# Two-layer adaLN transformer: rotary attention, top-2 MoE, gated attention, GELU feed-forward

A Trainium2 kernel in raw Bass, and a series of changes to it. Each change is traced through the code, then its result is given.

The kernel runs eight batches through four pipeline stages, P, A, B and C, and `LAG` makes stage s work on batch `i - LAG[s]` in iteration i of `walk`. Each engine traces its own steps in the sequence `ORDER`: an unrolled prologue, a `Fori` loop in which all four stages are live, and an unrolled epilogue. A setup part first loads constants, splits weights into high and low parts and computes the adaLN modulation rows, which are counted on `s_c`, `s_sv`, `s_sa`, `s_sg` and `s_sx`. After that, every step increments a named semaphore, and `after` waits for `b * PER_BATCH[name] + k`. `bank_waits` derives, from the step sequence, which earlier use of a shared PSUM bank such as `m0` or `m1` must have finished.

## The inputs

The reference program's inputs, by name, type and shape:

~~~text
L0_attn_x: float32 [8, 512, 128]
L0_attn_w_qkv: float32 [384, 128]
L0_attn_w_out: float32 [128, 128]
L0_ffn_gate_kernel: float32 [128, 8]
L0_ffn_w0_kernel: float32 [8, 128, 256]
L0_ffn_w1_kernel: float32 [8, 128, 256]
L0_ffn_wo_kernel: float32 [8, 256, 128]
L0_c: float32 [8, 128]
L0_wmod: float32 [128, 768]
L1_attn_ln_g: float32 [128]
L1_attn_ln_b: float32 [128]
L1_attn_W_hidden: float32 [128, 512]
L1_attn_b_hidden: float32 [512]
L1_attn_W_qk: float32 [128, 256]
L1_attn_b_qk: float32 [256]
L1_attn_os_gamma: float32 [2, 256]
L1_attn_os_beta: float32 [2, 256]
L1_attn_W_out: float32 [256, 128]
L1_attn_b_out: float32 [128]
L1_ffn_w1: float32 [8, 128, 512]
L1_ffn_b1: float32 [8, 512]
L1_ffn_w2: float32 [8, 512, 128]
L1_ffn_b2: float32 [8, 128]
L1_c: float32 [8, 128]
L1_wmod: float32 [128, 768]
~~~

## The kernel

This version passes the check below. Parts that the changes do not touch are left out, as marked.

~~~python
import numpy as np
import concourse.bass as bass
from concourse import mybir
from contextlib import ExitStack
NB, S, D = 8, 512, 128
P = 128
NT = S // P
HEADS, HD = 16, 8
GH = 4
GROUPS = HEADS // GH
PARTS = 3
STACK = HD * PARTS * PARTS
NEX, HID = 8, 256
HALVES = HID // P
UNITS = NEX * HALVES
QK = 256
HCH = 4
FCH = 4
EPS = 1e-5
GELU_C, GELU_A = 0.7978845608028654, 0.044715
LAG = {"P": -1, "A": 0, "B": 1, "C": 2}
def step_order():
    at = []
    def put(time, stage, step, *args):
        at.append((time, len(at), stage, step, args))
# ... lines 26 to 102 left out
ORDER = step_order()
# ... lines 104 to 117 left out
PER_BATCH = {
# ... lines 119 to 134 left out
def adaln_two_layers(nc, a, out):
    dt = mybir.dt
    f32, f32r, bf16, u32 = dt.float32, dt.float32r, dt.bfloat16, dt.uint32
    ALU = mybir.AluOpType
    ACT = mybir.ActivationFunctionType
    AX = mybir.AxisListType.X
    ctx = ExitStack()
    with ctx:
        used = []
        def sb(name, shape, dtype=f32):
            used.append((name, int(np.prod(shape[1:])) * (2 if dtype == bf16 else 4)))
            return ctx.enter_context(nc.sbuf_tensor(name, shape, dtype))
        def bank(name):
            return ctx.enter_context(nc.psum_tensor(name, [P, 512], f32))
        sig = {name: ctx.enter_context(nc.semaphore(name)) for name in PER_BATCH}
        def after(eng, name, b, k):
            value = b * PER_BATCH[name] + k
            if isinstance(value, int) and value <= 0:
                return
            eng.wait_ge(sig[name], value)
        def after_all(eng, *waits):
            counts = [(sig[name], b * PER_BATCH[name] + k) for name, b, k in waits]
            counts = [(s, v if isinstance(v, int) else eng.to_reg(v)) for s, v in counts
                      if not isinstance(v, int) or v > 0]
            eng.wait_ge(s_c, 16 * N_CONST)
            for s, v in counts:
                eng.wait_ge(s, v)
        mod_d = nc.dram_tensor("mod_d", [2, NB, 6 * D], f32).ap()
        parts_d = nc.dram_tensor("parts_d", [2, HEADS, HD, PARTS, PARTS, S], bf16).ap()
# ... lines 164 to 185 left out
        rot1, rot2, rem = sb("rot1", [P, S]), sb("rot2", [P, S]), sb("rem", [P, S])
        parts = sb("parts", [P, PARTS, S], bf16)
        vtok = sb("vtok", [P, NT, D])
        qs, ks = sb("qs", [STACK + PARTS, HEADS, S], bf16), sb("ks", [STACK + PARTS, HEADS, S], bf16)
        vaug = sb("vaug", [P, NT, HEADS, 32])
        probs = sb("probs", [P, 2, GH, S])
        ga, wog = sb("ga", [P, D]), sb("wog", [P, D])
        negmax, mrem = sb("negmax", [P, 2, 16]), sb("mrem", [P, 16])
        mpart = sb("mpart", [P, PARTS, 16], bf16)
        mrow = sb("mrow", [PARTS * 16, P], bf16)
        pvs, rsum, otok, x1 = sb("pvs", [P, S]), sb("rsum", [P, 16]), sb("otok", [P, NT, D]), sb("x1", [P, NT, D])
        oT = pvs
# ... lines 198 to 200 left out
        bmod, gb0 = sb("bmod", [P, 2]), sb("gb0", [P, D])
        logits, top, topi = sb("logits", [P, NT, NEX]), sb("top", [P, NT, 8]), sb("topi", [P, NT, 8], u32)
        pick = sb("pick", [P, 6, NT, NEX])
        pw = sb("pw", [P, 5, NT, 1])
        th, uu = sb("th", [P, S]), sb("uu", [P, S])
# ... lines 206 to 232 left out
        s_c = ctx.enter_context(nc.semaphore("constants_loaded"))
        s_sx = ctx.enter_context(nc.semaphore("setup_pe"))
        s_sv = ctx.enter_context(nc.semaphore("setup_vector"))
        s_sa = ctx.enter_context(nc.semaphore("setup_scalar"))
        s_sg = ctx.enter_context(nc.semaphore("setup_gpsimd"))
        s_md = ctx.enter_context(nc.semaphore("mod_stored"))
        s_ones = ctx.enter_context(nc.semaphore("ones_rows_loaded"))
# ... lines 240 to 242 left out
        raw_h = otok[:, :, :].rearrange("p t d -> p (t d)")
        rawc = [acc[:, 0, 0:NB], acc[:, 1, 0:NB]]
        tanc = [acc[:, 2, 0:NB], acc[:, 3, 0:NB]]
        silc = [acc[:, 0, 64:64 + NB], acc[:, 1, 64:64 + NB]]
        wmod = [kq[:, 0, :, :].rearrange("p t n -> p (t n)")[:, 0:6 * D],
                kq[:, 1, :, :].rearrange("p t n -> p (t n)")[:, 0:6 * D]]
        mu_f = mu[:, :, :].rearrange("p a s -> p (a s)")
        modr = [mu_f[0:NB, L * 2 * S:L * 2 * S + 6 * D] for L in range(2)]
        modt = [uu[0:NB, 0:2 * D], th[0:NB, 0:2 * D]]
        wqT, w2T = x2, hc
        x_d = a["L0_attn_x"].rearrange("b (t p) d -> b p t d", p=P)
        out_d = out.rearrange("b (t p) d -> b p t d", p=P)
        block = ctx.enter_context(nc.Block())
        def walk(eng, do):
            def iteration(i, live):
                at = {s: i - LAG[s] for s in live}
                for stage, step, args in ORDER:
                    if stage in live and (stage, step) in do:
                        do[stage, step](at[stage], *args)
            def alive(i):
                return [s for s in LAG if 0 <= i - LAG[s] < NB]
            first = max(LAG.values()) + 1
            last = NB + min(LAG.values())
            for i in range(min(LAG.values()), first):
                iteration(i, alive(i))
            with eng.Fori(first, last) as i:
                iteration(i, list(LAG))
            for i in range(last, NB + max(LAG.values())):
                iteration(i, alive(i))
        def bank_waits(uses, b, stage, step, *args):
            waits = []
            seq = [(s, n, g) for s, n, g in ORDER if (s, n) in uses]
            at = seq.index((stage, step, args))
            i = b + LAG[stage]
            before = seq[:at]
            if not isinstance(i, int):
                live = [before[-1]] if before else []
            else:
                live = [u for u in before if 0 <= i - LAG[u[0]] < NB][-1:]
            for s, n, g in live:
                name, count = uses[s, n]
                waits.append((name, i - LAG[s], count(*g)))
            if not live:
                for s in {u[0] for u in seq}:
                    prior = [u for u in seq if u[0] == s][-1]
                    name, count = uses[s, prior[1]]
                    pb = i - 1 - LAG[s]
                    if isinstance(pb, int) and not 0 <= pb < NB:
                        if pb < 0:
                            continue
                        pb = NB - 1
                    waits.append((name, pb, count(*prior[2])))
            return waits
        def bank_free(eng, uses, b, stage, step, *args):
            for wait in bank_waits(uses, b, stage, step, *args):
                after(eng, *wait)
        def mm3(out_ap, w_hi, w_lo, x_hi, x_lo):
            nc.tensor.matmul(out_ap, w_lo, x_hi, start=True, stop=False)
            nc.tensor.matmul(out_ap, w_hi, x_lo, start=False, stop=False)
            return nc.tensor.matmul(out_ap, w_hi, x_hi, start=False, stop=True)
        def as_f32(ap):
            return ap.bitcast(f32)
        @block.sync
        def _(sp):
            count = [0]
            def const(dst, src, **kw):
                sp.dma_start(dst, src, **kw).then_inc(s_c, 16)
                count[0] += 1
            for L in range(2):
                with nc.allow_non_contiguous_dma("column forms of small vectors"):
                    const(rawc[L], a[f"L{L}_c"].rearrange("b d -> d b"), allow_slow_non_contiguous=True)
                const(wmod[L], a[f"L{L}_wmod"])
            const(ident[:, :], a["ident"])
            const(identb[:, :], a["identb"])
            rows = a["L0_attn_w_qkv"].rearrange("(h c d) i -> c h d i", c=3, d=HD)
            for c in range(3):
                const(raw_qkv[:, c, :], rows[c])
            const(raw_qkv[:, 3, :], a["L0_attn_w_out"])
            const(cosT[:, :], a["cosT"])
            const(sinT[:, :], a["sinT"])
            const(nhalf[:, :], a["nhalf"])
            const(iota8[:, :], a["iota8"])
            const(raw0.rearrange("p (e h) -> p e h", e=NEX), a["L0_ffn_w0_kernel"].rearrange("e p h -> p e h"))
            const(raw1.rearrange("p (e h) -> p e h", e=NEX), a["L0_ffn_w1_kernel"].rearrange("e p h -> p e h"))
            const(eo[:, :, :, :], a["L0_ffn_wo_kernel"].rearrange("e (f p) d -> p e f d", p=P))
            const(gate_w[:, :], a["L0_ffn_gate_kernel"])
            const(raw_h, a["L1_attn_W_hidden"])
            const(wqk[:, :], a["L1_attn_W_qk"])
            const(bh[:, :], a["L1_attn_b_hidden"].rearrange("(c p) -> p c", p=P), allow_slow_non_contiguous=True)
            row = lambda name: a[name].rearrange("(o n) -> o n", o=1)
            const(bqk[:, :], row("L1_attn_b_qk").to_broadcast([P, QK]))
            for n in range(2):
                const(gam[:, n, :], a["L1_attn_os_gamma"][n:n + 1, :].to_broadcast([P, QK]))
                const(bet[:, n, :], a["L1_attn_os_beta"][n:n + 1, :].to_broadcast([P, QK]))
            const(ln_gb[:, 0:1], a["L1_attn_ln_g"].rearrange("(p o) -> p o", o=1))
            const(ln_gb[:, 1:2], a["L1_attn_ln_b"].rearrange("(p o) -> p o", o=1))
            const(wout[:, :, :], a["L1_attn_W_out"].rearrange("(c p) d -> p c d", p=P))
            const(bout[:, :], row("L1_attn_b_out").to_broadcast([P, D]))
            assert count[0] == N_CONST, count[0]
            sp.dma_start(ks[STACK:STACK + PARTS, :, :], a["ones"]).then_inc(s_ones, 16)
            for L in range(2):
                sp.wait_ge(s_sv, SV_MOD[L])
                sp.dma_start(mod_d[L], modr[L]).then_inc(s_md, 16)
            sp.wait_ge(s_md, 32)
            sp.wait_ge(s_sv, SV_END)
            sp.wait_ge(s_sa, SA_END)
            sp.wait_ge(s_sg, SG_END)
            sp.wait_ge(s_sx, SX_END)
            def mod_cols(L, b, n):
                return mod_d[L, b, n * D:(n + 2) * D].rearrange("(n d) -> d n", d=D)
            def mod_row(L, b, n):
                return mod_d[L, b, n * D:(n + 1) * D].rearrange("(o d) -> o d", o=1).to_broadcast([P, D])
            def p_load(b):
                after_all(sp, ("p_xn", b - 1, 1))
                sp.dma_start(xp[:, :, :], x_d[b]).then_inc(sig["p_in"], 16)
                after_all(sp, ("p_hT", b - 1, 1))
                sp.dma_start(pmod[:, :], mod_cols(0, b, 0), allow_slow_non_contiguous=True)\
                    .then_inc(sig["p_in"], 16)
            def p_store(b, which):
                after_all(sp, ("p_part2", b, which + 1))
                if which == 1:
                    for n in range(PARTS):
                        sp.dma_start(parts_d[1].rearrange("h d a b s -> (h d) a b s")[:, :, n, :],
                                     parts[:, :, :]).then_inc(sig["p_stored1"], 16)
                    return
                after_all(sp, *((f"p_stack{g}", b - 1, 32) for g in range(GROUPS)))
                sp.dma_start(parts_d[0].rearrange("h d a b s -> (h d) a b s"),
                             parts[:, :, :].unsqueeze(1).to_broadcast([P, PARTS, PARTS, S]))\
                    .then_inc(sig["p_stored0"], 16)
            def p_stack(b, g):
                after_all(sp, ("p_stored0", b, 16), ("p_stored1", b, 16 * PARTS), ("a_sef", b - 1, 16 * (g + 1)))
                for n, dst in enumerate((qs, ks)):
                    sp.dma_start(dst[0:STACK, GH * g:GH * (g + 1), :],
                                 parts_d[n, GH * g:GH * (g + 1)].rearrange("h d a b s -> (d a b) h s"))\
                        .then_inc(sig[f"p_stack{g}"], 16)
            def a_load(b):
                after_all(sp, ("a_wog", b - 1, 1))
                sp.dma_start(ga[:, :], mod_row(0, b, 2)).then_inc(sig["a_in"], 16)
            def mrow_out(b, g):
                after_all(sp, ("a_mrow", b, g + 1))
                for n in range(PARTS):
                    sp.dma_start(qs[STACK + n:STACK + n + 1, GH * g:GH * (g + 1), :]
                                 .rearrange("o h (t s) -> o (h t) s", s=P),
                                 mrow[16 * n:16 * n + 16, :]).then_inc(sig["a_row"], 16)
# ... lines 387 to 407 left out
            def c_outp(b):
                after_all(sp, ("c_out", b, 1))
                sp.dma_start(out_d[b], yout[:, :, :]).then_inc(sig["c_stored"], 16)
            walk(sp, {("P", "load"): p_load, ("P", "store"): p_store, ("P", "stack"): p_stack,
                      ("P", "mrow"): mrow_out, ("A", "load"): a_load, ("A", "mrow"): mrow_out,
                      ("B", "load"): b_load, ("C", "load"): c_load, ("C", "outp"): c_outp})
            sp.wait_ge(sig["c_stored"], 16 * NB)
        @block.tensor
        def _(pe):
            pe.wait_ge(s_c, 16 * N_CONST)
            for n in range(4):
                last = nc.tensor.transpose(m0[:, n * P:(n + 1) * P], raw_qkv[:, n, :], ident[:, :])
            last.then_inc(s_sx, 1)
            pe.wait_ge(s_sv, SV_SILU)
            for L in range(2):
                for half in range(2):
                    dst = (w0p, w1p, se[0], se[1])[2 * L + half]
                    last = nc.tensor.matmul(dst[0:NB, 0:3 * D], silc[L], wmod[L][:, half * 3 * D:(half + 1) * 3 * D],
                                            start=True, stop=True)
            last.then_inc(s_sx, 1)
            pe.wait_ge(s_sv, SV_END)
            pe.wait_ge(s_sa, SA_END)
            pe.wait_ge(s_sg, SG_END)
            pe.wait_ge(s_ones, 16)
            def transposes(bank_ap, src, name, wait, uses, *step):
                def run(b, *g):
                    after(pe, wait[0], b, wait[1] + (g[0] if g else 0))
                    bank_free(pe, uses, b, *step, *g)
                    for t in range(NT):
                        last = nc.tensor.transpose(bank_ap[:, t * P:(t + 1) * P], src[:, t, :], ident[:, :])
                    last.then_inc(sig[name], 1)
                return run
            p_xT = transposes(m1, xpn, "p_xT", ("p_xn", 1), M1_USES, "P", "xT")
            b_xT = transposes(m0, xbn, "b_xT", ("b_xn", 1), M0_USES, "B", "xT")
            c_xT = transposes(m1, xcn, "c_xT", ("c_xn2", 1), M1_USES, "C", "xT")
            c_xT3 = transposes(m1, xcn, "c_xT3", ("c_xn3", 1), M1_USES, "C", "xT3")
            oT_t = transposes(m0, otok, "a_oT", ("a_o", GROUPS), M0_USES, "B", "oT")
            pvs4 = pvs[:, :].rearrange("p (t q) -> p t q", t=NT)
            def proj(b, n):
                after(pe, "p_lo", b, 1)
                bank_free(pe, M1_USES, b, "P", "proj", n)
                mm3(m1[:, :], wp_hi[:, n, :], wp_lo[:, n, :], hp_hi[:, :], hp_lo[:, :]).then_inc(sig["p_proj"], 1)
            def v(b):
                bank_free(pe, M1_USES, b, "P", "v")
                for t in range(NT):
                    at = slice(t * P, (t + 1) * P)
                    last = mm3(m1[:, at], hp_hi[:, at], hp_lo[:, at], wp_hi[:, 4, :], wp_lo[:, 4, :])
                last.then_inc(sig["p_v"], 1)
            def smax(b, g, n):
# ... lines 457 to 459 left out
                after(pe, "a_max", b, 16 * g + n)
                nc.tensor.matmul(sm[:, :], qs[0:STACK, h, t * P:(t + 1) * P], ks[0:STACK, h, :],
                                 start=True, stop=True).then_inc(sig["a_smf"], 1)
            def mT(stage):
                def run(b, g):
                    after_all(pe, ("a_mp", b, 4 * (g + 1)), *bank_waits(M0_USES, b, stage, "mT", g))
                    nc.tensor.transpose(m0[0:PARTS * 16, 0:P // 2].bitcast(bf16),
                                        mpart[:, :, :].rearrange("p n c -> p (n c)"),
                                        identb[:, :]).then_inc(sig["a_mT"], 1)
                return run
            def sexp(b, g, kt, j):
                n = 16 * g + 4 * kt + j
                if n % 16 == 0:
                    after(pe, "a_row", b, 16 * PARTS * (g + 1))
                after(pe, "a_exp", b, max(n - 1, 0))
                h = GH * g + j
                nc.tensor.matmul(se[n % 2][:, :], ks[:, h, kt * P:(kt + 1) * P], qs[:, h, :],
                                 start=True, stop=True).then_inc(sig["a_sef"], 1)
            def pvm(b, g, kt):
# ... lines 479 to 486 left out
            def pvT(stage, step):
                def run(b, *g):
                    n = g[0] if g else GROUPS - 1
                    after(pe, "a_pvs", b, n + 1)
                    bank_free(pe, M0_USES, b, stage, step, *g)
                    for t in range(NT):
                        last = nc.tensor.transpose(m0[:, t * P:(t + 1) * P], pvs4[:, t, :], ident[:, :])
                    last.then_inc(sig["a_pvT"], 1)
                return run
# ... lines 496 to 503 left out
            def gate(b):
                after(pe, "b_hT", b, 1)
                bank_free(pe, M0_USES, b, "B", "gate")
                for t in range(NT):
                    last = nc.tensor.matmul(m0[:, t * NEX:(t + 1) * NEX], hb[:, t * P:(t + 1) * P], gate_w[:, :],
                                            start=True, stop=True)
                last.then_inc(sig["b_gate"], 1)
            def unit(b, u):
                if u == 0:
                    after(pe, "b_lo", b, 1)
                at = slice(u * P, (u + 1) * P)
                after(pe, "b_u", b, u)
                mm3(w0p[:, :], e0_hi[:, at], e0_lo[:, at], hb_hi[:, :], hb_lo[:, :]).then_inc(sig["b_w0"], 1)
                after(pe, "b_mu", b, u)
                mm3(w1p[:, :], e1_hi[:, at], e1_lo[:, at], hb_hi[:, :], hb_lo[:, :]).then_inc(sig["b_w1"], 1)
            def down(b, e):
# ... lines 520 to 534 left out
            def hid(b, c):
                after(pe, "c_lo", b, 1)
                bank_free(pe, M1_USES, b, "C", "hid", c)
                at = slice(c * P, (c + 1) * P)
                mm3(m1[:, :], wh_hi[:, at], wh_lo[:, at], n_hi[:, :], n_lo[:, :]).then_inc(sig["c_hp"], 1)
# ... lines 540 to 580 left out
        def _(act):
            act.wait_ge(s_c, 16 * N_CONST)
            for L in range(2):
                nc.scalar.activation(tanc[L], rawc[L], ACT.Tanh, scale=0.5).then_inc(s_sa, 1)
# ... lines 585 to 588 left out
            for n in range(2):
                nc.scalar.activation(gam[:, n, :], gam[:, n, :], ACT.Copy, scale=0.5).then_inc(s_sa, 1)
            act.wait_ge(s_sv, SV_END)
            act.wait_ge(s_sg, SG_END)
            act.wait_ge(s_sx, SX_END)
            def copy_in(name, src, dst, wait, free):
                def run(b):
                    after(act, wait, b, 1)
                    after(act, free, b - 1, 1)
                    nc.scalar.activation(dst, src, ACT.Copy).then_inc(sig[name], 1)
                return run
            def modulate(name, src, dst, mod, wait, free):
                shift, scale = mod
                def run(b):
                    after(act, wait, b, 1)
                    after(act, *free(b))
                    nc.scalar.activation(dst, src, ACT.Identity, bias=shift, scale=scale).then_inc(sig[name], 1)
                return run
            def mrow_in(b, g):
                after(act, "a_mT", b, g + 1)
                after(act, "a_row", b, 16 * PARTS * g)
                nc.scalar.activation(mrow[:, :], m0[0:PARTS * 16, 0:P // 2].bitcast(bf16), ACT.Copy)\
                    .then_inc(sig["a_mrow"], 1)
            def exp(b, g, kt, j):
                n = 16 * g + 4 * kt + j
                after(act, "a_sef", b, n + 1)
                if j == 0:
                    after(act, "a_pv", b, max(4 * g + kt - 1, 0))
                nc.scalar.activation(probs[:, kt % 2, j, :], se[n % 2][:, :], ACT.Exp).then_inc(sig["a_exp"], 1)
            def pvcopy(b, g=GROUPS - 1):
                after(act, "a_pv", b, NT * (g + 1))
                after(act, "a_pvT", b, g)
                nc.scalar.activation(pvs[:, :], pv[:, :], ACT.Copy).then_inc(sig["a_pvs"], 1)
            def vcopy_out(b):
                after(act, "p_v", b, 1)
                after(act, "a_vc", b - 1, 1)
                nc.scalar.activation(vtok[:, :, :].rearrange("p t d -> p (t d)"), m1[:, :], ACT.Copy)\
                    .then_inc(sig["p_vn"], 1)
            def route(b):
                after(act, "b_dif", b, 1)
                nc.scalar.activation(pw[:, 1, :, :], pw[:, 0, :, :], ACT.Exp).then_inc(sig["b_e2"], 1)
            def unit(b, u):
                after(act, "b_w0", b, u + 1)
                after(act, "b_u", b, u)
                nc.scalar.activation(th[:, :], w0p[:, :], ACT.Tanh, scale=0.5).then_inc(sig["b_tanh"], 1)
            def qkt(b, p):
                after(act, "c_qz", b, p + 1)
                after(act, "c_qs", b, p)
                nc.scalar.activation(qt[:, :, :], qz[:, :, :], ACT.Tanh, scale=0.5).then_inc(sig["c_qt"], 1)
# ... lines 638 to 653 left out
            def up(b, c):
                after(act, "c_up", b, c + 1)
                after(act, "c_gl", b, c)
                nc.scalar.activation(uz[:, :], m1[:, :], ACT.Identity, bias=b1[:, c:c + 1]).then_inc(sig["c_uz"], 1)
                nc.scalar.activation(u2[:, :], m1[:, :], ACT.Square, bias=b1[:, c:c + 1]).then_inc(sig["c_u2"], 1)
            def upg(b, c):
                after(act, "c_ub", b, c + 1)
                after(act, "c_wo", b, 1)
                nc.scalar.activation(ut[:, :], u2[:, :], ACT.Tanh, scale=GELU_C).then_inc(sig["c_ut"], 1)
# ... lines 663 to 671 left out
                ("C", "nT"): modulate("c_nT", m1[:, :], nt, (ln_gb[:, 1:2], ln_gb[:, 0:1]), "c_xT",
                                      lambda b: ("c_xT", b, 1)),
                ("C", "nT3"): modulate("c_nT3", m1[:, :], nt, (cmod[:, 0:1], cmod[:, 1:2]), "c_xT3",
                                       lambda b: ("c_in", b, 112)),
                ("C", "qkz"): qkt, ("C", "hid"): hid, ("C", "simexp"): simexp, ("C", "up"): up, ("C", "upg"): upg})
        @block.vector
        def _(dve):
            V = nc.vector
            done = [0]
            def link(ins):
                ins.then_inc(s_sv, 1)
                done[0] += 1
                dve.wait_ge(s_sv, done[0])
            link(V.memset(vaug[:, :, :, :], 0.0))
            link(V.memset(vaug[:, :, :, HD:HD + 1], 1.0))
            dve.wait_ge(s_c, 16 * N_CONST)
            dve.wait_ge(s_sa, 2)
            for L in range(2):
                link(V.scalar_tensor_tensor(out=tanc[L], in0=tanc[L], scalar=1.0, in1=rawc[L], op0=ALU.add,
                                            op1=ALU.mult))
                link(V.tensor_scalar(silc[L], tanc[L], 0.5, None, ALU.mult))
            assert done[0] == SV_SILU
            dve.wait_ge(s_sx, 1)
            link(V.tensor_copy(wqT[:, :, :].rearrange("p n c -> p (n c)"), m0[:, :]))
            link(V.tensor_copy(wo0T[:, :], wqT[:, 3, :]))
            for n in range(2):
                pair = wqT[:, n, :].rearrange("p (i two) -> p i two", two=2)
                turned = w2T[:, n, :].rearrange("p (i two) -> p i two", two=2)
                link(V.tensor_scalar(turned[:, :, 0:1], pair[:, :, 1:2], -1.0, None, ALU.mult))
                link(V.tensor_copy(turned[:, :, 1:2], pair[:, :, 0:1]))
            for n, src in enumerate((wqT[:, 0, :], w2T[:, 0, :], wqT[:, 1, :], w2T[:, 1, :], wqT[:, 2, :])):
                link(V.tensor_copy(wp_hi[:, n, :], src))
                link(V.tensor_tensor(wp_lo[:, n, :], src, as_f32(wp_hi[:, n, :]), ALU.subtract))
            dve.wait_ge(s_sx, 2)
            for L in range(2):
                r, t = modr[L], modt[L]
                for half in range(2):
                    link(V.tensor_copy(r[:, half * 3 * D:(half + 1) * 3 * D],
                                       (w0p, w1p, se[0], se[1])[2 * L + half][0:NB, 0:3 * D]))
                for n in (1, 4):
                    link(V.tensor_scalar(r[:, n * D:(n + 1) * D], r[:, n * D:(n + 1) * D], 1.0, None, ALU.add))
                for n in (2, 5):
                    gt, sg = r[:, n * D:(n + 1) * D], t[:, 0:D]
                    mg = t[:, D:2 * D]
                    link(V.tensor_scalar(sg, gt, 0.0, 2.0, ALU.is_ge, ALU.mult))
                    link(V.tensor_scalar(sg, sg, -1.0, None, ALU.add))
                    link(V.tensor_scalar(mg, gt, -1.0, None, ALU.mult))
                    link(V.tensor_tensor(mg, mg, gt, ALU.max))
                    link(V.tensor_scalar(mg, mg, 0.25, None, ALU.max))
                    link(V.tensor_tensor(gt, mg, sg, ALU.mult))
                assert done[0] == SV_MOD[L], (L, done[0])
            dve.wait_ge(s_sa, SA_END)
            link(V.tensor_tensor(wh_lo[:, :], raw_h, as_f32(wh_hi[:, :]), ALU.subtract))
            link(V.tensor_tensor(e0_lo[:, :], raw0, as_f32(e0_hi[:, :]), ALU.subtract))
            assert done[0] == SV_END, done[0]
            dve.wait_ge(s_sg, SG_END)
            dve.wait_ge(s_md, 32)
            def norm_stats(key, src, wait, name):
                def run(b):
                    for w in wait:
                        after(dve, w[0], b, w[1])
                    for t in range(NT):
                        last = V.bn_stats(stats[key][:, t, :], src[:, t, :])
                    last.then_inc(sig[name + "s"], 1)
                    after_all(dve, (name + "s", b, 1))
                    for t in range(NT):
                        last = V.bn_aggr(mv[key][:, t, :], stats[key][:, t, :])
                    last.then_inc(sig[name], 1)
                return run
            def normalise(key, src, dst, wait, name, free):
                def run(b):
                    after(dve, wait, b, 1)
                    after(dve, *free(b))
                    for t in range(NT):
                        last = V.tensor_scalar(dst[:, t, :], src[:, t, :], mv[key][:, t, 0:1], rstd[key][:, t:t + 1],
                                               ALU.subtract, ALU.mult)
                    last.then_inc(sig[name], 1)
# ... lines 749 to 755 left out
            def smax(b, g, n):
                after(dve, "a_smf", b, 16 * g + n + 1)
                if n == 0:
                    after(dve, "a_mp", b, max(4 * (g - 1), 0))
                V.tensor_reduce(negmax[:, g % 2, n:n + 1], sm[:, :], AX, ALU.max, negate=True)\
                    .then_inc(sig["a_max"], 1)
            def mparts(b, g):
# ... lines 763 to 783 left out
            def over_t(row):
                return row.unsqueeze(1).to_broadcast([P, NT, D])
            def bank_t(b_):
                return b_[:, :].rearrange("p (t d) -> p t d", t=NT)
            def do_x1(b):
                after(dve, "a_y", b, 1)
                after(dve, "a_xin", b, 16)
                V.tensor_tensor(x1[:, :, :], bank_t(m0), x1[:, :, :], ALU.add).then_inc(sig["a_x1"], 1)
            def do_wog(b):
                after(dve, "a_in", b, 16)
                after(dve, "a_y", b - 1, 1)
                V.tensor_tensor(wog[:, :], wo0T[:, :], ga[:, :], ALU.mult).then_inc(sig["a_wog"], 1)
            def do_logits(b):
                after(dve, "b_gate", b, 1)
                V.tensor_copy(logits[:, :, :].rearrange("p t n -> p (t n)"), m0[:, 0:NT * NEX])\
                    .then_inc(sig["b_lg"], 1)
            def do_top(b):
                after_all(dve, ("b_lg", b, 1))
                for t in range(NT):
                    last = V.max(top[:, t, :], logits[:, t, :])
                last.then_inc(sig["b_tops"], 1)
                after_all(dve, ("b_tops", b, 1))
                for t in range(NT):
                    last = V.max_index(topi[:, t, :], top[:, t, :], logits[:, t, :])
                last.then_inc(sig["b_top"], 1)
                V.tensor_tensor(pw[:, 0, :, :], top[:, :, 1:2], top[:, :, 0:1], ALU.subtract)\
                    .then_inc(sig["b_dif"], 1)
            def do_weights(b):
                n = [0]
                def link_b(ins):
                    ins.then_inc(sig["b_route"], 1)
                    n[0] += 1
                    after(dve, "b_route", b, n[0])
                bc = lambda ap: ap.to_broadcast([P, NT, NEX])
                after(dve, "b_e2", b, 1)
                after(dve, "b_top", b, 1)
                after(dve, "b_acc", b - 1, NEX)
                link_b(V.tensor_scalar(pw[:, 2, :, :], pw[:, 1, :, :], 1.0, 2.0, ALU.add, ALU.mult))
                link_b(V.reciprocal(pw[:, 3, :, :], pw[:, 2, :, :]))
                V.tensor_tensor(pw[:, 4, :, :], pw[:, 3, :, :], pw[:, 1, :, :], ALU.mult)
                io = iota8[:, :].unsqueeze(1).to_broadcast([P, NT, NEX])
                link_b(V.tensor_copy(pick[:, 4, :, :], topi[:, :, :]))
                V.tensor_tensor(pick[:, 0, :, :], io, bc(pick[:, 4, :, 0:1]), ALU.is_equal)
                link_b(V.tensor_tensor(pick[:, 1, :, :], io, bc(pick[:, 4, :, 1:2]), ALU.is_equal))
                V.tensor_tensor(pick[:, 2, :, :], pick[:, 0, :, :], bc(pw[:, 3, :, :]), ALU.mult)\
                    .then_inc(sig["b_route"], 1)
                V.tensor_tensor(pick[:, 3, :, :], pick[:, 1, :, :], bc(pw[:, 4, :, :]), ALU.mult)\
                    .then_inc(sig["b_route"], 1)
                n[0] += 2
                after(dve, "b_route", b, n[0])
                link_b(V.tensor_tensor(pick[:, 5, :, :], pick[:, 2, :, :], pick[:, 3, :, :], ALU.add))
            def unit(b, u):
                after(dve, "b_tanh", b, u + 1)
                after(dve, "b_mu", b, u)
                V.scalar_tensor_tensor(out=uu[:, :], in0=th[:, :], scalar=1.0, in1=w0p[:, :],
                                       op0=ALU.add, op1=ALU.mult).then_inc(sig["b_u"], 1)
                after(dve, "b_w1", b, u + 1)
                after(dve, "b_u", b, u + 1)
                after(dve, "b_down", b, max(u // 2 - 1, 0))
                V.tensor_tensor(mu[:, u % 4, :], uu[:, :], w1p[:, :], ALU.mult).then_inc(sig["b_mu"], 1)
            def down(b, e):
                after(dve, "b_down", b, e + 1)
                if e == 0:
                    after(dve, "b_route", b, 7)
                else:
                    after(dve, "b_acc", b, e)
                for t in range(NT):
                    w, got = pick[:, 5, t, e:e + 1], m0[:, t * D:(t + 1) * D]
                    if e == 0:
                        last = V.tensor_scalar(acc[:, t, :], got, w, None, ALU.mult)
# ... lines 854 to 857 left out
            def do_x2(b):
                after(dve, "b_acc", b, NEX)
                after(dve, "b_in", b, 32)
                V.tensor_tensor(acc[:, :, :], acc[:, :, :], over_t(gb0[:, :]), ALU.mult).then_inc(sig["b_t"], 1)
# ... lines 862 to 871 left out
            def qks(b, p):
                after(dve, "c_qt", b, p + 1)
                V.scalar_tensor_tensor(out=qz[:, :, :], in0=qt[:, :, :], scalar=1.0, in1=qz[:, :, :], op0=ALU.add,
                                       op1=ALU.mult).then_inc(sig["c_qs"], 1)
# ... lines 876 to 886 left out
            def simmax(b):
                after(dve, "c_sim", b, 1)
                V.tensor_reduce(cst[:, 0, :], m1[:, :].rearrange("p (n c) -> p n c", n=2), AX, ALU.max, negate=True)\
                    .then_inc(sig["c_nm"], 1)
                after(dve, "c_nm", b, 1)
# ... lines 892 to 905 left out
            def res(b):
                after(dve, "c_o", b, 1)
                after(dve, "c_lo", b, 1)
                after(dve, "c_qk", b, 2)
                V.tensor_tensor(tc[:, :, :], bank_t(m1), over_t(bout[:, :]), ALU.add).then_inc(sig["c_o1"], 1)
            def upa(b, c):
                after(dve, "c_u2", b, c + 1)
                V.tensor_scalar(u2[:, :], u2[:, :], GELU_A, 1.0, ALU.mult, ALU.add).then_inc(sig["c_ua"], 1)
            def upg(b, c):
                after(dve, "c_ut", b, c + 1)
                V.scalar_tensor_tensor(out=gl[:, c, :], in0=ut[:, :], scalar=1.0, in1=uz[:, :], op0=ALU.add,
                                       op1=ALU.mult).then_inc(sig["c_gl"], 1)
            def fin(b):
                after(dve, "c_dn", b, 1)
                V.scalar_tensor_tensor(out=tc[:, :, :], in0=bank_t(m1), scalar=0.5, in1=over_t(b2[:, :]),
                                       op0=ALU.mult, op1=ALU.add).then_inc(sig["c_y1"], 1)
# ... lines 922 to 940 left out
        def _(pool):
            G = nc.gpsimd
            pool.wait_ge(s_c, 16 * N_CONST)
            pool.wait_ge(s_sa, 4)
            G.tensor_tensor(e1_lo[:, :], raw1, as_f32(e1_hi[:, :]), ALU.subtract).then_inc(s_sg, 1)
            pool.wait_ge(s_sv, SV_END)
            pool.wait_ge(s_sa, SA_END)
            pool.wait_ge(s_sx, SX_END)
            def deviation(key, wait, eps, name):
                def run(b):
                    after_all(pool, (wait, b, 1))
                    G.tensor_scalar(rstd[key][:, :].unsqueeze(2), mv[key][:, :, 1:2], EPS, None, ALU.add)\
                        .then_inc(sig[eps], 1)
                    after(pool, eps, b, 1)
                    G.tensor_tensor(rstd[key][:, :], rstd[key][:, :], nhalf[:, :], ALU.pow).then_inc(sig[name], 1)
                return run
            def upper(src, dst, wait, name, free):
                def run(b):
                    after_all(pool, (wait(b)), (free(b)))
                    G.tensor_copy(dst[:, :], src).then_inc(sig[name], 1)
                return run
            def lower(src, hi_, dst, wait, name):
                def run(b):
                    after(pool, wait, b, 1)
                    G.tensor_tensor(dst[:, :], src, as_f32(hi_[:, :]), ALU.subtract).then_inc(sig[name], 1)
                return run
            def split(b, n):
                dst = parts
                after(pool, "p_rot", b, 2 * n + 2)
                if n == 1:
                    after(pool, "p_stored0", b, 16)
                else:
                    after(pool, "p_stored1", b - 1, 16 * PARTS)
                G.tensor_tensor(rem[:, :], rot1[:, :], rot2[:, :], ALU.add).then_inc(sig["p_sum"], 1)
                after_all(pool, ("p_sum", b, n + 1))
# ... lines 976 to 982 left out
            def vcopy(b):
                after_all(pool, ("p_vn", b, 1), ("a_pv", b - 1, 16))
                G.tensor_copy(vaug[:, :, :, 0:HD], vtok[:, :, :].rearrange("p t (h d) -> p t h d", h=HEADS))\
                    .then_inc(sig["a_vc"], 1)
            def over_t(row):
                return row.unsqueeze(1).to_broadcast([P, NT, D])
# ... lines 989 to 1016 left out
            def upa(b, c):
                after(pool, "c_ua", b, c + 1)
                after(pool, "c_uz", b, c + 1)
                G.tensor_tensor(u2[:, :], u2[:, :], uz[:, :], ALU.mult).then_inc(sig["c_ub"], 1)
            def fin(b):
                after(pool, "c_y1", b, 1)
                G.tensor_tensor(tc[:, :, :], tc[:, :, :], over_t(cgb[:, :]), ALU.mult).then_inc(sig["c_yg"], 1)
                after(pool, "c_yg", b, 1)
                G.tensor_tensor(yout[:, :, :], tc[:, :, :], x3[:, :, :], ALU.add).then_inc(sig["c_out"], 1)
            walk(pool, {
                ("P", "rstd"): deviation("p", "p_mv", "p_eps", "p_rstd"),
                ("P", "hi"): upper(hp, hp_hi, lambda b: ("p_hT", b, 1), "p_hi", lambda b: ("p_v", b - 1, 1)),
                ("P", "lo"): lower(hp, hp_hi, hp_lo, "p_hi", "p_lo"), ("P", "split"): split,
                ("A", "vcopy"): vcopy, ("B", "rstd"): deviation("b", "b_mv", "b_eps", "b_rstd"),
                ("B", "hi"): upper(hb, hb_hi, lambda b: ("b_hT", b, 1), "b_hi", lambda b: ("b_w1", b - 1, UNITS)),
                ("B", "lo"): lower(hb, hb_hi, hb_lo, "b_hi", "b_lo"),
                ("C", "rstd"): deviation("c", "c_mv", "c_eps", "c_rstd"), ("C", "mod"): mod,
                ("C", "rstd2"): deviation("c", "c_mv2", "c_eps2", "c_rstd2"),
                ("C", "hi"): upper(nt, n_hi, lambda b: ("c_nT", b, 1), "c_hi", lambda b: ("c_hp", b - 1, HCH)),
                ("C", "lo"): lower(nt, n_hi, n_lo, "c_hi", "c_lo"),
                ("C", "qkgb"): qkgb, ("C", "res"): res,
                ("C", "rstd3"): deviation("c", "c_mv3", "c_eps3", "c_rstd3"),
                ("C", "upa"): upa, ("C", "fin"): fin})
N_CONST = 30
SV_SILU = 6
SV_MOD = (38, 54)
SV_END = 56
SA_END = 8
SG_END = 1
SX_END = 2
PER_BATCH.update({n + "s": 1 for n in ("p_mv", "b_mv", "c_mv", "c_mv2", "c_mv3", "b_top")})
_INS = ['L0_attn_x', 'L0_attn_w_qkv', 'L0_attn_w_out', 'L0_ffn_gate_kernel', 'L0_ffn_w0_kernel', 'L0_ffn_w1_kernel',
        'L0_ffn_wo_kernel', 'L0_c', 'L0_wmod', 'L1_attn_ln_g', 'L1_attn_ln_b', 'L1_attn_W_hidden',
        'L1_attn_b_hidden', 'L1_attn_W_qk', 'L1_attn_b_qk', 'L1_attn_os_gamma', 'L1_attn_os_beta', 'L1_attn_W_out',
        'L1_attn_b_out', 'L1_ffn_w1', 'L1_ffn_b1', 'L1_ffn_w2', 'L1_ffn_b2', 'L1_c', 'L1_wmod']
def shape_constants():
    import ml_dtypes
    ids = np.arange(HD // 2, dtype=np.float32)
    theta = np.power(np.float32(10000.0), np.float32(2.0) * ids / np.float32(HD)).astype(np.float32)
    ang = (np.arange(S, dtype=np.float32)[:, None] / theta).astype(np.float32)
    rows = [np.repeat(f(ang).astype(np.float32), 2, axis=1).T for f in (np.cos, np.sin)]
    cosT, sinT = (np.ascontiguousarray(np.tile(r, (HEADS, 1))) for r in rows)
    return {"cosT": cosT, "sinT": sinT, "ident": np.eye(P, dtype=np.float32),
            "identb": np.eye(P, dtype=ml_dtypes.bfloat16),
            "nhalf": np.full((P, NT), -0.5, np.float32),
            "iota8": np.tile(np.arange(NEX, dtype=np.float32), (P, 1)),
            "ones": np.ones((PARTS, HEADS, S), ml_dtypes.bfloat16)}
def kernel(**inputs):
    import concourse.bacc as bacc
    from concourse.bass_utils import run_bass_kernel_spmd
    nc = bacc.Bacc("TRN2", target_bir_lowering=False, num_devices=1)
    arrays, args = {}, {}
    given = {name: np.ascontiguousarray(inputs[name]) for name in _INS}
    for name, value in {**given, **shape_constants()}.items():
        arrays[f"in_{name}"] = value
        args[name] = nc.dram_tensor(f"in_{name}", value.shape, mybir.dt.from_np(value.dtype), kind="ExternalInput").ap()
    out = nc.dram_tensor("out", (NB, S, D), mybir.dt.float32, kind="ExternalOutput").ap()
    adaln_two_layers(nc, args, out)
    r = run_bass_kernel_spmd(nc, [arrays], core_ids=[0])
    return r.results[0]["out"]
~~~

## The check

Each version is built for the chip and then run in the instruction-level simulator with its race detector on. The run must end, and the outputs must be finite and agree with the reference within bounds. A version can fail by a data race (a PSUM bank conflict among them), a semaphore race, a deadlock, NaN or inf, wrong values, a read of memory that it has not written, or a refusal by the build. The simulator fills memory that was never written with NaN and refuses most reads of bytes that still belong to an earlier tile.

## Change 1, to the kernel above

~~~diff
--- before.py
+++ after.py
@@ -261,13 +261,13 @@
                         do[stage, step](at[stage], *args)
             def alive(i):
                 return [s for s in LAG if 0 <= i - LAG[s] < NB]
-            first = max(LAG.values()) + 1
+            first = max(LAG.values())
             last = NB + min(LAG.values())
             for i in range(min(LAG.values()), first):
                 iteration(i, alive(i))
             with eng.Fori(first, last) as i:
                 iteration(i, list(LAG))
-            for i in range(last, NB + max(LAG.values())):
+            for i in range(last, NB + first):
                 iteration(i, alive(i))
         def bank_waits(uses, b, stage, step, *args):
             waits = []
~~~

The change starts the `Fori` loop of `walk` at `max(LAG.values())`, one iteration earlier, and writes the epilogue's end as `NB + first`. Two things are to be checked: whether every `after`, `after_all` and `bank_waits` count that stage C forms from batch -1 is already satisfied when computed at run time, and whether prologue, loop and epilogue together run each stage exactly once for each batch.

`after` and `after_all` form `b * PER_BATCH[name] + k`, where `k` counts increments within one batch and so does not exceed `PER_BATCH[name]`. At i = 2 stage C has batch 0, and its `b - 1` is -1, so the sum is zero or less. For example, `("c_hp", b - 1, HCH)` becomes -4 + 4 = 0. Inside the loop `bank_waits` names C's last bank use with `i - 1 - LAG[s]` = -1, and the same bound applies. Here each `k` with batch -1 equals `PER_BATCH[name]`, so each of these counts is exactly 0; semaphores start at zero and rise, so these waits pass at once. For the other stages `bank_waits` names P 2, A 1 and B 0, which the prologue issued.

`alive(2)` gives P 3, A 2, B 1 and C 0, all within 0 to 7, so it equals `list(LAG)`, and `live = [before[-1]]` names a step that really runs. The prologue, i = -1 to 1, covers P 0–2, A 0–1 and B 0. The loop, i = 2 to 6, covers P 3–7, A 2–6, B 1–5 and C 0–4. The epilogue, i = 7 to 9, adds A 7, B 6–7 and C 5–7. Every stage sees each batch once, and `c_stored` reaches 128.

Verdict: it passes the check.

Result: the version passed the check.

## Change 2, to the kernel above

~~~diff
--- before.py
+++ after.py
@@ -313,7 +313,6 @@
                     const(rawc[L], a[f"L{L}_c"].rearrange("b d -> d b"), allow_slow_non_contiguous=True)
                 const(wmod[L], a[f"L{L}_wmod"])
             const(ident[:, :], a["ident"])
-            const(identb[:, :], a["identb"])
             rows = a["L0_attn_w_qkv"].rearrange("(h c d) i -> c h d i", c=3, d=HD)
             for c in range(3):
                 const(raw_qkv[:, c, :], rows[c])
@@ -339,7 +338,9 @@
             const(wout[:, :, :], a["L1_attn_W_out"].rearrange("(c p) d -> p c d", p=P))
             const(bout[:, :], row("L1_attn_b_out").to_broadcast([P, D]))
             assert count[0] == N_CONST, count[0]
-            sp.dma_start(ks[STACK:STACK + PARTS, :, :], a["ones"]).then_inc(s_ones, 16)
+            sp.wait_ge(s_sv, SV_ONES)
+            for n in range(PARTS):
+                sp.dma_start(ks[STACK + n:STACK + n + 1, :, :], parts[0:HEADS, n, :]).then_inc(s_ones, 16)
             for L in range(2):
                 sp.wait_ge(s_sv, SV_MOD[L])
                 sp.dma_start(mod_d[L], modr[L]).then_inc(s_md, 16)
@@ -428,7 +429,7 @@
             pe.wait_ge(s_sv, SV_END)
             pe.wait_ge(s_sa, SA_END)
             pe.wait_ge(s_sg, SG_END)
-            pe.wait_ge(s_ones, 16)
+            pe.wait_ge(s_ones, 16 * PARTS)
             def transposes(bank_ap, src, name, wait, uses, *step):
                 def run(b, *g):
                     after(pe, wait[0], b, wait[1] + (g[0] if g else 0))
@@ -684,7 +685,10 @@
                 dve.wait_ge(s_sv, done[0])
             link(V.memset(vaug[:, :, :, :], 0.0))
             link(V.memset(vaug[:, :, :, HD:HD + 1], 1.0))
+            link(V.memset(parts[:, :, :], 1.0))
+            assert done[0] == SV_ONES
             dve.wait_ge(s_c, 16 * N_CONST)
+            link(V.tensor_copy(identb[:, :], ident[:, :]))
             dve.wait_ge(s_sa, 2)
             for L in range(2):
                 link(V.scalar_tensor_tensor(out=tanc[L], in0=tanc[L], scalar=1.0, in1=rawc[L], op0=ALU.add,
@@ -1037,10 +1041,11 @@
                 ("C", "qkgb"): qkgb, ("C", "res"): res,
                 ("C", "rstd3"): deviation("c", "c_mv3", "c_eps3", "c_rstd3"),
                 ("C", "upa"): upa, ("C", "fin"): fin})
-N_CONST = 30
-SV_SILU = 6
-SV_MOD = (38, 54)
-SV_END = 56
+N_CONST = 29
+SV_ONES = 3
+SV_SILU = 8
+SV_MOD = (40, 56)
+SV_END = 58
 SA_END = 8
 SG_END = 1
 SX_END = 2
@@ -1057,10 +1062,8 @@
     rows = [np.repeat(f(ang).astype(np.float32), 2, axis=1).T for f in (np.cos, np.sin)]
     cosT, sinT = (np.ascontiguousarray(np.tile(r, (HEADS, 1))) for r in rows)
     return {"cosT": cosT, "sinT": sinT, "ident": np.eye(P, dtype=np.float32),
-            "identb": np.eye(P, dtype=ml_dtypes.bfloat16),
             "nhalf": np.full((P, NT), -0.5, np.float32),
-            "iota8": np.tile(np.arange(NEX, dtype=np.float32), (P, 1)),
-            "ones": np.ones((PARTS, HEADS, S), ml_dtypes.bfloat16)}
+            "iota8": np.tile(np.arange(NEX, dtype=np.float32), (P, 1))}
 def kernel(**inputs):
     import concourse.bacc as bacc
     from concourse.bass_utils import run_bass_kernel_spmd
~~~

The change builds `identb` and the ones rows of `ks` on chip, from `ident` and a memset of `parts`, instead of loading them from DRAM. Two things are to be checked: whether the three `s_ones` DMAs read `parts` after its memset and before `split` overwrites it, and whether `N_CONST` and the `SV_` constants match the new instruction counts, so that `identb` is written before `mT` reads it.

`link(V.memset(parts[:, :, :], 1.0))` is the third linked instruction, and SP waits for `s_sv` at `SV_ONES` = 3 before its three DMAs. The three memsets stand before the vector engine's first wait on anything but its own `s_sv`, so SP cannot block them. Each DMA moves 16 x 512 bf16 ones into one of partitions 72 to 74 of `ks` and adds 16, for 48 in all. The tensor engine waits for `16 * PARTS` = 48 before its walk. `split` writes `parts` only after `p_rot` at 2n + 2; it adds `rot1` and `rot2`, made from what `proj` leaves in `m1`, and `proj` is queued behind that wait. The reads have finished by then.

One `const` call is gone, so 30 becomes 29. On the vector engine the memset is instruction 3 and the `identb` copy 4, and the four silu instructions end at 8. The next 16 give 24, each modulation row 16 more, 40 and 56, and the two residuals 58. All match the constants. The copy reads `ident` after `16 * N_CONST`, ones and zeros are exact in bf16, and the tensor engine waits for `SV_END` before any `mT`.

Verdict: it passes the check.

Result: the version passed the check.

## Change 3, on top of change 1

~~~diff
--- before.py
+++ after.py
@@ -261,7 +261,7 @@
                         do[stage, step](at[stage], *args)
             def alive(i):
                 return [s for s in LAG if 0 <= i - LAG[s] < NB]
-            first = max(LAG.values())
+            first = max(LAG.values()) + 1
             last = NB + min(LAG.values())
             for i in range(min(LAG.values()), first):
                 iteration(i, alive(i))
~~~

The change sets `first` in `walk` to `max(LAG.values()) + 1`, so one more iteration is unrolled before the `Fori` loop, while the epilogue still ends at `NB + first`. Two things are to be checked: whether the epilogue's last iteration has an empty `alive(i)` and emits nothing on any engine, and whether the unrolled iterations and the loop meet without skipping or repeating a batch of any stage.

`max(LAG.values())` is 2, so `first` is 3 and `range(last, NB + first)` is 7 to 10. At i = 10 the batches would be P 11, A 10, B 9 and C 8, all outside 0 to 7. `alive(10)` is therefore empty. `iteration` then builds an empty `at`, and its test `stage in live` fails for every entry of `ORDER`, so no engine receives an instruction or a wait from it.

The unrolled prologue runs i = -1 to 2: P 0–3, A 0–2, B 0–1 and C 0. The loop runs i = 3 to 6: P 4–7, A 3–6, B 2–5 and C 1–4. Iterations 7 to 9 add A 7, B 6–7 and C 5–7. Each stage covers 0 to 7 once, and `c_outp` brings `c_stored` to 8 x 16 = 128.

Iteration 2 now has integer batches. `after` and `after_all` drop counts of zero or less, such as -4 + 4 for `c_hp`, and `bank_waits` skips the negative `pb` of stage C while keeping P 2, A 1 and B 0. At i = 3 the loop's previous batches are P 3, A 2, B 1 and C 0, which the prologue has just issued.

Verdict: it passes the check.

Result: the version passed the check.
